# A change to a kernel

A Trainium2 kernel in Tile for eight cores. Each change is traced through the code before it is run; then its result is given, and at the end why.

## The inputs

From the reference program:

~~~python
kernel_name = 'mk_seq_preln_d1_jaxref_r8_60cff7'
_drawn_inputs = setup_float32
def setup_float32(seed: int=0):
    np.random.seed(seed)
    _w = jnp.asarray
    def _L0_attn_setup():
        import jax, jax.numpy as jnp
        import numpy as np
        D_MODEL, D_STATE, BATCH, SEQ_LEN = (128, 64, 4, 512)
        key = jax.random.key(0)
        k1, k2, k3, k4 = jax.random.split(key, 4)
        x = jax.random.normal(k1, (BATCH, SEQ_LEN, D_MODEL), dtype=jnp.float32)
        A = jax.random.normal(k2, (D_STATE, D_STATE), dtype=jnp.float32) * 0.01
        B = jax.random.normal(k3, (D_STATE, D_MODEL), dtype=jnp.float32) * 0.01
        C = jax.random.normal(k4, (D_MODEL, D_STATE), dtype=jnp.float32) * 0.01
        D = jnp.ones((D_MODEL,), dtype=jnp.float32)
        return {'x': x, 'A': A, 'B': B, 'C': C, 'D': D}
    _L0_attn_in = _L0_attn_setup()
    def _L0_ffn_setup():
        import jax, jax.numpy as jnp
        import numpy as np
        B, S, H, F, E = (1, 256, 128, 256, 8)
        def _swiglu(x, wg, wu, wd):
            return jax.nn.silu(x @ wg.T) * (x @ wu.T) @ wd.T
        key = jax.random.key(0)
        ks = jax.random.split(key, 8)
        sc = 1.0 / np.sqrt(H)
        scf = 1.0 / np.sqrt(F)
        return {'hidden_states': jax.random.normal(ks[0], (B, S, H), jnp.float32), 'gate_w': jax.random.normal(ks[1], (E, H), jnp.float32) * sc, 'shared_gate': jax.random.normal(ks[2], (F, H), jnp.float32) * sc, 'shared_up': jax.random.normal(ks[3], (F, H), jnp.float32) * sc, 'shared_down': jax.random.normal(ks[4], (H, F), jnp.float32) * scf, 'r_gate': jax.random.normal(ks[5], (E, F, H), jnp.float32) * sc, 'r_up': jax.random.normal(ks[6], (E, F, H), jnp.float32) * sc, 'r_down': jax.random.normal(ks[7], (E, H, F), jnp.float32) * scf}
    _L0_ffn_in = _L0_ffn_setup()
    _d = {'L0_attn_x': _L0_attn_in['x'], 'L0_attn_A': _L0_attn_in['A'], 'L0_attn_B': _L0_attn_in['B'], 'L0_attn_C': _L0_attn_in['C'], 'L0_attn_D': _L0_attn_in['D'], 'L0_ffn_gate_w': _L0_ffn_in['gate_w'], 'L0_ffn_shared_gate': _L0_ffn_in['shared_gate'], 'L0_ffn_shared_up': _L0_ffn_in['shared_up'], 'L0_ffn_shared_down': _L0_ffn_in['shared_down'], 'L0_ffn_r_gate': _L0_ffn_in['r_gate'], 'L0_ffn_r_up': _L0_ffn_in['r_up'], 'L0_ffn_r_down': _L0_ffn_in['r_down']}
    _x0 = _d['L0_attn_x']
    _d['L0_attn_x'] = jax.random.normal(jax.random.fold_in(jax.random.key(0), 1), (16, 512, 128), dtype=_x0.dtype)
    del _x0
    return _d
def setup_float32(seed=0):
    import zlib
    import numpy as np
    out = dict(_drawn_inputs(seed))
    spreads = {'L0_attn_D': (1.0, 0.2)}
    factors = {'L0_attn_A': 35.827, 'L0_attn_B': 4.788, 'L0_attn_C': 4.686}
    for name, (base, spread) in spreads.items():
        noise = np.random.default_rng([zlib.crc32(name.encode()), seed]).standard_normal(out[name].shape)
        drawn = base * np.exp(spread * noise) if base else spread * noise
        out[name] = jnp.asarray(drawn.astype(out[name].dtype))
    for name, factor in factors.items():
        out[name] = (out[name] * factor).astype(out[name].dtype)
    return out
def setup_inputs():
    return {k: jnp.asarray(v).astype(jnp.bfloat16) for k, v in setup_float32(0).items()}
~~~

## The kernel

This version passes the check below.

~~~python
from concourse import bass, mybir
from concourse.libnrt import (
    PhysicalAddress,
    get_dma_mask_from_physical,
    logical_to_physical_core_id,
)
BF = mybir.dt.bfloat16
F16 = mybir.dt.float16
F32 = mybir.dt.float32
I32 = mybir.dt.int32
AF = mybir.ActivationFunctionType
OP = mybir.AluOpType
AX = mybir.AxisListType
ET = mybir.EngineType
NE = 8
CAP = 64
CORES = 8
SHIFT = 319
BIG = 2048
def input_shard_spec():
    eight = ("core_a", "core_b", "hbm")
    four = ("core_b", "hbm")
    return {"L0_attn_x": (eight, None, None)} | {
        n: (four, None, None) for n in ("L0_ffn_r_gate", "L0_ffn_r_up", "L0_ffn_r_down")}
def phys_of(lg, node):
    return logical_to_physical_core_id(lg % 128, node, trn_type="TRN2")
def die_of(arm):
    rank = arm.logical % CORES
    base = arm.logical - rank
    first = rank - rank % 4
    return rank, base, first, [phys_of(base + first + i, arm.node_id_4) for i in range(4)]
def sent_by(arm):
    return sum(bin(get_dma_mask_from_physical(arm.pa.phys, to)).count("1") for to in die_of(arm)[3])
def kernel(tc, ins, outs):
    nc = tc.nc
    V, S, G, T, Y = nc.vector, nc.scalar, nc.gpsimd, nc.tensor, nc.sync
    x_in = ins["L0_attn_x"]
    out = outs[0]
    with (
        tc.sbuf_pool(name="sb", bufs=1) as sb,
        tc.tile_pool(name="psf", bufs=6, space=bass.MemoryType.PSUM) as psf,
        tc.tile_pool(name="psx", bufs=1, space=bass.MemoryType.PSUM) as psx,
        tc.sbuf_pool(name="rot", bufs=3) as rot,
    ):
        def st(name, shape, dt=BF):
            return sb.tile(shape, dt, name=name, tag=name)
        cnt = [0]
        def ps(dt=F32):
            cnt[0] += 1
            t = psf.tile([128, 512], F32, name=f"ps{cnt[0]}", tag="t")
            return t[:] if dt == F32 else t[:].bitcast(dt)
        x_sb = st("x_sb", [128, 2, 2, 2, 128])
        epst = st("epst", [128, 1], F32)
        G.memset(epst[:], 1e-5)
        warm = st("warm", [128, 1], F32)
        for k, q in ((0, Y), (1, S)):
            q.dma_start(
                out=x_sb[:, k].rearrange("p s j d -> p s (j d)"),
                in_=x_in[:, k * 256:(k + 1) * 256, :].rearrange("s (p j) d -> p s (j d)", j=2),
            )
        S.activation(warm[:], epst[:], AF.Sqrt, bias=epst[:], scale=1.0)
        own = st("own", [128, 2, 3, 256])
        for i, nm in enumerate(("L0_ffn_r_gate", "L0_ffn_r_up")):
            Y.dma_start(out=own[:, :, i], in_=ins[nm][:, :, :].rearrange("e (p j) h -> p e (j h)", j=2))
        Y.dma_start(out=own[:, :, 2], in_=ins["L0_ffn_r_down"][:, :, :].rearrange("e h f -> h e f"))
        Bn = st("Bn", [64, 128])
        Y.dma_start(out=Bn[:], in_=ins["L0_attn_B"][:, :])
        A = ins["L0_attn_A"]
        acol = st("acol", [128, 1])
        Y.dma_start(out=acol[:], in_=bass.AP(getattr(A, "tensor", A), 0, [[0, 2], [65, 64], [1, 1]]))
        Dcol = st("Dcol", [128, 1])
        Y.dma_start(out=Dcol[:], in_=ins["L0_attn_D"][:].rearrange("(p o) -> p o", o=1))
        C = ins["L0_attn_C"]
        Cn = st("Cn", [128, 128])
        Y.dma_start(out=Cn[:].rearrange("p (i c) -> p i c", i=2), in_=bass.AP(getattr(C, "tensor", C), 0, [[64, 128], [0, 2], [1, 64]]))
        gwn = st("gwn", [8, 128])
        Y.dma_start(out=gwn[:], in_=ins["L0_ffn_gate_w"][:, :])
        shr = st("shr", [128, 3, 256])
        for i, nm in enumerate(("L0_ffn_shared_gate", "L0_ffn_shared_up")):
            Y.dma_start(out=shr[:, i], in_=ins[nm][:, :].rearrange("(p j) h -> p (j h)", j=2))
        Y.dma_start(out=shr[:, 2], in_=ins["L0_ffn_shared_down"][:, :])
        mhalf = st("mhalf", [128, 4], F32)
        G.memset(mhalf[:], -0.5)
        ones = st("ones", [128, 128])
        G.memset(ones[:], 1.0)
        onesh = st("onesh", [128, 128], F16)
        G.memset(onesh[:], 1.0)
        CTb = st("CTb", [128, 2, 128])
        identb = st("identb", [128, 128], BF)
        G.affine_select(identb[:], ones[:], [[-1, 128]], OP.is_equal, 0.0, base=0, channel_multiplier=1)
        identh = st("identh", [128, 128], F16)
        G.affine_select(identh[:], onesh[:], [[-1, 128]], OP.is_equal, 0.0, base=0, channel_multiplier=1)
        us = st("us", [128, 128])
        w1 = st("w1", [128, 128])
        eoff = st("eoff", [128, 2, 8])
        ei = st("ei", [128, 2, 8], I32)
        iota = st("iota", [128, 8, CAP], F16)
        iota2 = st("iota2", [128, 8, CAP], F16)
        ioi = st("ioi", [128, 8, CAP], I32)
        npi = st("npi", [128, 1], I32)
        npm = st("npm", [128, 1], F32)
        def consts_late():
            G.memset(CTb[:], 0.0)
            G.affine_select(us[:], ones[:], [[1, 128]], OP.is_gt, 0.0, base=0, channel_multiplier=-1)
            G.affine_select(w1[:], us[:], [[-1, 128]], OP.not_equal, -float(BIG), base=0, channel_multiplier=1)
            G.iota(ei[:], [[0, 2], [256, 8]], base=0, channel_multiplier=0)
            G.tensor_copy(eoff[:], ei[:])
            G.iota(ioi[:], [[256, 8], [1, CAP]], base=-BIG, channel_multiplier=0)
            G.tensor_copy(iota[:], ioi[:])
            G.iota(npi[:], [[0, 1]], base=SHIFT, channel_multiplier=-1)
            G.tensor_copy(npm[:], npi[:])
            G.tensor_scalar(npm[64:128], npm[64:128], float(CAP - 256), None, OP.add)
        class LN:
            def __init__(self, nm, n, src, dst):
                self.n, self.src, self.dst = n, src, dst
                self.stt = st(nm + "st", [128, n, 6], F32)
                self.mv = st(nm + "mv", [128, n, 2], F32)
                self.std = st(nm + "std", [128, n], F32)
                self.rstd = st(nm + "rstd", [128, n], F32)
                self.nb = st(nm + "nb", [128, n], F32)
            def stats(self, *js):
                for j in js:
                    V.bn_stats(self.stt[:, j], self.src(j))
            def aggr(self):
                for j in range(self.n):
                    V.bn_aggr(self.mv[:, j], self.stt[:, j])
            def sqrt(self):
                S.activation(self.std[:], self.mv[:, :, 1], AF.Sqrt, bias=epst[:], scale=1.0)
            def recip(self, nb=True):
                V.reciprocal(self.rstd[:], self.std[:])
                if nb:
                    V.scalar_tensor_tensor(self.nb[:], self.mv[:, :, 0], -1.0, self.rstd[:], OP.mult, OP.mult)
            def rsqrt_pool(self):
                G.tensor_scalar(self.std[:], self.mv[:, :, 1], 1e-5, None, OP.add)
                G.tensor_tensor(self.rstd[:], self.std[:], mhalf[:, 0:self.n], OP.pow)
            def nbias_pool(self):
                G.tensor_tensor(self.nb[:], self.mv[:, :, 0], self.rstd[:], OP.mult)
                G.tensor_scalar(self.nb[:], self.nb[:], -1.0, None, OP.mult)
            def nbias(self):
                V.scalar_tensor_tensor(self.nb[:], self.mv[:, :, 0], -1.0, self.rstd[:], OP.mult, OP.mult)
            def apply(self, j, e):
                if e is S:
                    S.activation(self.dst(j), self.src(j), AF.Identity, bias=self.nb[:, j:j + 1], scale=self.rstd[:, j:j + 1])
                else:
                    e.tensor_scalar(self.dst(j), self.src(j), self.mv[:, j, 0:1], self.rstd[:, j:j + 1], OP.subtract, OP.mult)
        xn = st("xn", [128, 2, 4, 128])
        xnT = st("xnT", [128, 2, 2, 256])
        hT = st("hT", [128, 512])
        smallT = st("smallT", [128, 72])
        diagD = st("diagD", [128, 128])
        BT, gwT = smallT[:, 0:64], smallT[:, 64:72]
        X1 = [psx.tile([128, 512], F32, name=f"X1{s}", tag=f"X1{s}") for s in range(2)]
        x2n = st("x2n", [128, 2, 4, 128])
        x2nT = st("x2nT", [128, 2, 512])
        mine = [st(f"mine{i}", [128, 768]) for i in range(2)]
        Wsh = st("Wsh", [128, 768])
        WG = [st(f"WG{i}", [128, 4, 512]) for i in range(2)]
        WD = [st(f"WD{i}", [128, 4, 256]) for i in range(2)]
        def wgu(e, i, b):
            o = i * 256 + b * 128
            return Wsh[:, o:o + 128] if e == 8 else WG[e % 2][:, e // 2, o:o + 128]
        def wdn(e, b):
            o = b * 128
            return Wsh[:, 512 + o:640 + o] if e == 8 else WD[e % 2][:, e // 2, o:o + 128]
        Dc32 = st("Dc32", [128, 1], F32)
        def x1blk(k, m):
            return X1[k][:, m * 128:(m + 1) * 128]
        stp = {}
        def small_b():
            stp[0] = ps(BF)
            T.transpose(stp[0][:, 0:64], Bn[:], identb[0:64, 0:64])
        def small_b_ev():
            S.copy(BT, stp[0][:, 0:64])
        def small_d():
            G.tensor_copy(Dc32[:], Dcol[:])
            G.tensor_scalar(diagD[:], identb[:], Dc32[:, 0:1], None, OP.mult)
        def small_c():
            stp[1] = ps(BF)
            T.transpose(stp[1][:, 0:128], Cn[:], identb[:])
            T.transpose(stp[1][:, 128:136], gwn[:], identb[0:8, 0:8])
        def small_c_ev():
            S.copy(CTb[0:64, 0], stp[1][0:64, 0:128])
            S.copy(CTb[64:128, 1], stp[1][64:128, 0:128])
            S.copy(gwT, stp[1][:, 128:136])
        def x1_init(k):
            T.matmul(X1[k][:], identb[:], x_sb[:, k].rearrange("p s j d -> p (s j d)"), start=True, stop=False,
                     skip_group_check=True)
        xtp = {}
        def xn_T(k, s):
            tp = xtp[k, s] = ps(BF)
            for j in range(2):
                T.transpose(tp[:, j * 128:(j + 1) * 128], xn[:, k, 2 * s + j], identb[:])
        def xn_ev(k, s, e):
            (S.copy if e is S else V.tensor_copy)(xnT[:, k, s].rearrange("d (p j) -> d j p", j=2),
                                                  xtp[k, s][:, 0:256].rearrange("d (j p) -> d j p", j=2))
        bus = {}
        def bu(k):
            b = bus[k] = ps()
            for s in range(2):
                T.matmul(b[64 * s:64 * s + 64, 0:256], BT, xnT[:, k, s], start=True, stop=True)
        def scan(k, lo=0, hi=256):
            c = k * 256 + lo
            V.tensor_tensor_scan(hT[:, c:k * 256 + hi], acol[:, 0:1].to_broadcast([128, hi - lo]), bus[k][:, lo:hi],
                                 0.0 if c == 0 else hT[:, c - 1:c], OP.mult, OP.add)
        def dmm(k):
            for m in range(4):
                T.matmul(x1blk(k, m), xnT[:, k, m // 2].rearrange("d (p j) -> d j p", j=2)[:, m % 2], diagD[:],
                         start=False, stop=False, skip_group_check=True)
        def cmm(k):
            for j in range(2):
                T.matmul(X1[k][:].rearrange("p (s j d) -> p j s d", s=2, j=2)[:, j],
                         hT[:, k * 256:(k + 1) * 256].rearrange("c (p j) -> c j p", j=2)[:, j],
                         CTb[:], start=False, stop=False, skip_group_check=True)
        hots = st("hots", [128, 4, 2, 8])
        class R:
            def __init__(self, q):
                self.q, self.k, self.s = q, q // 2, q % 2
                self.slh = st(f"slh{q}", [128, 2], F16)
                self.slot = st(f"slot{q}", [128, 2], F32)
                self.sc = st(f"sc{q}", [128, 2], F32)
                self.oh = hots[:, q]
                self.mx = st(f"mx{q}", [128, 2], F32)
                self.th = st(f"th{q}", [128, 2], F32)
                self.srow = st(f"srow{q}", [128, 256], F16)
                self.P = st(f"P{q}", [128, 2, 8 * CAP])
                self.PT = st(f"PT{q}", [128, 4, 256])
        def x2_T(r):
            r.bank = ps()
            for j in range(2):
                T.transpose(r.bank.bitcast(BF)[:, j * 128:(j + 1) * 128], x2n[:, r.k, 2 * r.s + j], identb[:])
        def x2_ev(r, e=S):
            (S.copy if e is S else V.tensor_copy)(x2nT[:, r.k, r.s * 256:(r.s + 1) * 256], r.bank.bitcast(BF)[:, 0:256])
        def logits(r):
            for j in range(2):
                o = r.s * 256 + j * 128
                T.matmul(r.bank[:, 128 + j * 8:136 + j * 8], x2nT[:, r.k, o:o + 128], gwT, start=True, stop=True,
                         skip_group_check=True)
        def top(r):
            V.tensor_reduce(r.mx[:], r.bank[:, 128:144].rearrange("p (j e) -> p j e", j=2), AX.X, OP.max)
        def hot(r):
            V.tensor_tensor(r.oh, r.bank[:, 128:144].rearrange("p (j e) -> p j e", j=2),
                            r.mx[:].unsqueeze(2).to_broadcast([128, 2, 8]), OP.is_equal)
        def score(r):
            S.activation(r.th[:], r.mx[:], AF.Tanh, scale=0.5)
        def cums(r):
            r.cum = r.bank[:, 144:160].rearrange("p (j e) -> p j e", j=2)
            T.matmul(r.cum, identb[:], eoff[:], start=True, stop=False, skip_group_check=True)
            T.matmul(r.cum, w1[:], r.oh, start=False, stop=False, skip_group_check=True)
            T.matmul(r.cum[:, 1], ones[:], r.oh[:, 0], start=False, stop=True, skip_group_check=True)
        def slots(r):
            V.tensor_reduce(r.slot[:], r.cum, AX.X, OP.min)
        def slots_h(r, e):
            e.tensor_copy(r.slh[:], r.slot[:])
        def scores(r, e):
            e.tensor_scalar(r.sc[:], r.th[:], 0.5, 0.5, OP.mult, OP.add)
        full = st("full", [1, 1], I32)
        cnb = {}
        def counts():
            cnb[0] = ps()
            for j in range(2):
                T.matmul(cnb[0][0:1, 0:32], ones[:, 0:1], hots[:, :, j], start=(j == 0), stop=(j == 1), skip_group_check=True)
        def flag():
            V.tensor_reduce(full[:], cnb[0][0:1, 0:32], AX.X, OP.max)
        over = {}
        def load_flag():
            over["n"] = nc.values_load(full[0:1, 0:1], engines=[ET.PE, ET.DVE, ET.Activation, ET.Pool, ET.SP], min_val=0,
                                       max_val=256)
        def mkP(r, j, e=V, dst=None, iota=iota):
            e.tensor_scalar((dst or r.P)[:, j], iota[:].rearrange("p e r -> p (e r)"), r.slot[:, j:j + 1], r.sc[:, j:j + 1],
                            OP.is_equal, OP.mult)
        def srows(r, bank=None):
            r.srp = bank or ps()
            for j in range(2):
                T.matmul(r.srp[:, j * 128:(j + 1) * 128], r.slh[:, j:j + 1].to_broadcast([128, 128]), identh[:],
                         start=True, stop=True)
        def srow_ev(r):
            S.activation(r.srow[:], r.srp[:, 0:256], AF.Identity, bias=npm[:], scale=1.0)
        def mkPT(r, c, e=V, dst=None):
            e.tensor_scalar((dst or r.PT)[:, c], r.srow[:], float(512 * c - BIG + SHIFT), None, OP.is_equal)
        def idle(n):
            tp = ps()
            for _ in range(n):
                T.matmul(tp[:, 0:128], ones[:], ones[:], start=True, stop=True)
        wtp = {}
        def w_T(src, w):
            tp = wtp[w] = ps(BF)
            for i in range(2):
                for j in range(2):
                    o = i * 256 + j * 128
                    T.transpose(tp[:, o:o + 128], src[:, i, j * 128:(j + 1) * 128], identb[:])
            for j in range(2):
                o = 512 + j * 128
                T.transpose(tp[:, o:o + 128], src[:, 2].rearrange("d (q j) -> d j q", j=2)[:, j], identb[:])
        def w_ev(w, dst, lo, hi, e=S):
            (S.copy if e is S else V.tensor_copy)(dst[:, lo:hi], wtp[w][:, lo:hi])
        def share(W, lo, sem):
            for arm in tc.SwitchCoreId([ET.Pool], n=512):
                rank, base, first, peers = die_of(arm)
                for i in range(2):
                    for n in (1, 2, 3, 0):
                        to = peers[(rank + n) % 4]
                        pa = PhysicalAddress.from_phys(to)
                        cc.remote_dma(W[i][:, rank - first], mine[i][:, lo:lo + W[i].shape[2]], remote_sem=cc.sems[sem],
                                      pid=pa.pnc, routing_id=pa.rid, local_sem=cc.sems[6],
                                      dma_engine_mask=get_dma_mask_from_physical(arm.pa.phys, to))
                cc.wait_inc(cc.sems[sem], 2 * sent_by(arm), acquire=[w[:] for w in W])
        recv = [st(f"recv{q}", [128, 8, 256]) for q in range(4)]
        class F:
            o, bank, bank2, bank3, part = "", None, None, None, 4
            def __init__(self, q):
                self.q, self.k, self.s = q, q // 2, q % 2
                self.gu, self.rg, self.ra, self.yps = {}, {}, {}, {}
                self.P, self.PT = r[q].P, r[q].PT
        def gather(f, j):
            if j == 0:
                f.gp = f.bank or ps()
            T.matmul(f.gp, x2n[:, f.k, f.s * 2 + j], f.P[:, j], start=(j == 0), stop=(j == 1))
        def gather_ev(f):
            f.xs = rot.tile([128, 8 * CAP], BF, name=f"xs{f.q}", tag="xs" + f.o, bufs=4)
            S.copy(f.xs[:], f.gp)
        def sh_mm(f):
            f.sp = [ps(), ps()]
            for i in range(2):
                for b in range(2):
                    T.matmul(f.sp[i][:, b * 256:(b + 1) * 256], wgu(8, i, b),
                             x2nT[:, f.k, f.s * 256:(f.s + 1) * 256], start=True, stop=True)
        def sh_silu(f):
            f.sg = rot.tile([128, 512], BF, name=f"sg{f.q}", tag="sg", bufs=2)
            S.activation(f.sg[:], f.sp[0], AF.Silu)
        def sh_mul(f):
            f.sa = rot.tile([128, 512], BF, name=f"sa{f.q}", tag="sa", bufs=2)
            V.tensor_tensor(f.sa[:], f.sg[:], f.sp[1], OP.mult)
        def sh_dn(f):
            for j in range(2):
                for b in range(2):
                    T.matmul(x1blk(f.k, f.s * 2 + j), f.sa[:, b * 256 + j * 128:b * 256 + (j + 1) * 128], wdn(8, b),
                             start=False, stop=False, skip_group_check=True)
        def gu_mm(f, h, i):
            f.gu[h, i] = (f.bank if i == 0 else f.bank3) or ps()
            for e4 in range(4):
                e = 4 * h + e4
                for b in range(2):
                    o = (e4 * 2 + b) * CAP
                    T.matmul(f.gu[h, i][:, o:o + CAP], wgu(e, i, b), f.xs[:, e * CAP:(e + 1) * CAP], start=True, stop=True)
        def silu_table():
            S.activation(warm[:], epst[:], AF.Silu)
        def gu_silu(f, h):
            f.rg[h] = rot.tile([128, 512], BF, name=f"rg{f.q}{h}", tag="rg" + f.o, bufs=16)
            S.activation(f.rg[h][:], f.gu[h, 0], AF.Silu)
        def gu_mul(f, h):
            f.ra[h] = rot.tile([128, 512], BF, name=f"ra{f.q}{h}", tag="ra" + f.o, bufs=16)
            V.tensor_tensor(f.ra[h][:], f.rg[h][:], f.gu[h, 1], OP.mult)
        def dn_mm(f, h):
            if h == 0 or f.part == 2:
                f.yp = f.bank2 or ps()
            for c in (2 * h, 2 * h + 1):
                for b in range(2):
                    for e2 in range(2):
                        o = ((c % 2 * 2 + e2) * 2 + b) * CAP
                        T.matmul(f.yp[64 * e2:64 * e2 + 64, c * 128:(c + 1) * 128], f.ra[h][:, o:o + CAP],
                                 wdn(2 * c + e2, b), start=(b == 0), stop=(b == 1), skip_group_check=True)
            f.yps[2 * h // f.part] = f.yp
        def y_ev(f, h=0):
            if h == 0:
                f.y = rot.tile([128, 512], BF, name=f"y{f.q}", tag="y" + f.o, bufs=4)
            lo, hi = h * f.part * 128, (h + 1) * f.part * 128
            S.copy(f.y[:, lo:hi], f.yps[h][:, lo:hi])
        def ungather(f, h=0):
            for c in range(h * f.part, (h + 1) * f.part):
                for j in range(2):
                    T.matmul(x1blk(f.k, f.s * 2 + j), f.PT[:, c, j * 128:(j + 1) * 128], f.y[:, c * 128:(c + 1) * 128],
                             start=False, stop=(c == 3), skip_group_check=True)
        def fin(f):
            S.copy(recv[f.q][:, 0], X1[f.k][:, f.s * 256:(f.s + 1) * 256])
        def overflow():
            banks = ps(), ps(), ps()
            V.tensor_copy(iota2[:], iota[:])
            with tc.For_i(0, 256 // CAP - 1, 1):
                V.tensor_scalar(iota2[:], iota2[:], float(CAP), None, OP.add)
                for q in range(4):
                    V.tensor_scalar(r[q].srow[:], r[q].srow[:], -float(CAP), None, OP.add)
                    f = F(q)
                    f.o, f.q = "o", f"o{q}"
                    f.bank, f.bank2, f.bank3 = banks
                    f.P = rot.tile([128, 2, 8 * CAP], BF, name=f"Po{q}", tag="Po", bufs=1)
                    f.PT = rot.tile([128, 4, 256], BF, name=f"PTo{q}", tag="PTo", bufs=1)
                    for j in range(2):
                        mkP(r[q], j, V, f.P, iota2)
                    for c in range(4):
                        mkPT(r[q], c, V, f.PT)
                    for j in range(2):
                        gather(f, j)
                    gather_ev(f)
                    for h in range(2):
                        for i in range(2):
                            gu_mm(f, h, i)
                        gu_silu(f, h)
                        gu_mul(f, h)
                        dn_mm(f, h)
                    y_ev(f)
                    ungather(f)
        l1 = [LN(f"l1{k}", 4, lambda m, k=k: x_sb[:, k, m // 2, m % 2], lambda m, k=k: xn[:, k, m]) for k in range(2)]
        l2 = [LN(f"l2{q}", 2, lambda j, q=q: x1blk(q // 2, q % 2 * 2 + j), lambda j, q=q: x2n[:, q // 2, q % 2 * 2 + j])
              for q in range(4)]
        r = [R(q) for q in range(4)]
        f = [F(q) for q in range(4)]
        f[3].part = 2
        with tc.collective(replica_groups=[list(range(8))], shared_outs=[r[:] for r in recv] + [w[:] for w in WG + WD], sems=8) as cc:
            with tc.manual_schedule(engines={ET.PE, ET.DVE, ET.Activation, ET.Pool}):
                idle(12)
                consts_late()
                x1_init(0)
                l1[0].stats(0, 1, 2, 3)
                x1_init(1)
                l1[0].aggr()
                l1[1].stats(2, 3)
                w_T(own[:, 1], 1)
                l1[0].sqrt()
                l1[0].recip(False)
                l1[0].nbias()
                l1[0].apply(2, V)
                small_b()
                w_T(own[:, 0], 0)
                l1[0].apply(3, S)
                l1[0].apply(0, V)
                l1[0].apply(1, V)
                small_b_ev()
                w_ev(1, mine[1], 0, 512, S)
                small_d()
                l1[1].stats(0, 1)
                xn_T(0, 1)
                xn_T(0, 0)
                l1[1].aggr()
                idle(2)
                xn_ev(0, 1, S)
                xn_ev(0, 0, V)
                small_c()
                l1[1].sqrt()
                idle(2)
                w_ev(0, mine[0], 512, 768, V)
                w_ev(1, mine[1], 512, 768, S)
                bu(0)
                l1[1].recip(False)
                small_c_ev()
                dmm(0)
                l1[1].nbias()
                l1[1].apply(0, G)
                scan(0)
                idle(3)
                l1[1].apply(1, S)
                w_T(shr, 2)
                w_ev(0, mine[0], 0, 512, S)
                l1[1].apply(3, V)
                l1[1].apply(2, V)
                cmm(0)
                w_ev(2, Wsh, 512, 768, V)
                w_ev(2, Wsh, 0, 512, S)
                xn_T(1, 0)
                share(WG, 0, 4)
                xn_T(1, 1)
                l2[0].stats(0, 1)
                idle(10)
                xn_ev(1, 0, S)
                l2[0].aggr()
                xn_ev(1, 1, S)
                share(WD, 512, 5)
                l2[1].stats(0, 1)
                l2[0].sqrt()
                bu(1)
                silu_table()
                l2[1].aggr()
                dmm(1)
                l2[0].recip(False)
                l2[1].rsqrt_pool()
                l2[0].apply(1, V)
                idle(10)
                l2[0].apply(0, V)
                scan(1, 0, 128)
                x2_T(r[0])
                idle(7)
                l2[0].nbias()
                scan(1, 128, 256)
                x2_ev(r[0], S)
                l2[1].nbias_pool()
                l2[1].apply(1, V)
                logits(r[0])
                cmm(1)
                top(r[0])
                l2[1].apply(0, S)
                sh_mm(f[0])
                hot(r[0])
                l2[2].stats(0, 1)
                score(r[0])
                x2_T(r[1])
                scores(r[0], G)
                l2[2].aggr()
                cums(r[0])
                l2[3].stats(0, 1)
                idle(5)
                x2_ev(r[1], S)
                l2[2].rsqrt_pool()
                sh_silu(f[0])
                slots(r[0])
                l2[3].aggr()
                logits(r[1])
                sh_mm(f[1])
                mkP(r[0], 0, V)
                mkP(r[0], 1, V)
                gather(f[0], 0)
                sh_mul(f[0])
                sh_silu(f[1])
                slots_h(r[0], G)
                gather(f[0], 1)
                l2[2].nbias_pool()
                idle(2)
                top(r[1])
                gather_ev(f[0])
                l2[3].rsqrt_pool()
                hot(r[1])
                srows(r[0])
                l2[2].apply(0, V)
                sh_dn(f[0])
                score(r[1])
                sh_mul(f[1])
                srow_ev(r[0])
                cums(r[1])
                gu_mm(f[0], 1, 0)
                l2[2].apply(1, S)
                gu_mm(f[0], 0, 1)
                slots(r[1])
                scores(r[1], V)
                gu_mm(f[0], 0, 0)
                gu_silu(f[0], 1)
                slots_h(r[1], V)
                mkP(r[1], 0, V)
                mkPT(r[0], 1, G)
                gu_mm(f[0], 1, 1)
                mkP(r[1], 1, V)
                gu_silu(f[0], 0)
                x2_T(r[2])
                gather(f[1], 0)
                gu_mul(f[0], 1)
                mkPT(r[0], 2, G)
                x2_ev(r[2], S)
                gather(f[1], 1)
                sh_dn(f[1])
                gu_mul(f[0], 0)
                gather_ev(f[1])
                logits(r[2])
                sh_mm(f[2])
                mkPT(r[0], 3, G)
                top(r[2])
                gu_mm(f[1], 0, 0)
                hot(r[2])
                score(r[2])
                l2[3].apply(0, V)
                sh_silu(f[2])
                dn_mm(f[0], 0)
                scores(r[2], V)
                mkPT(r[0], 0, G)
                l2[3].apply(1, V)
                dn_mm(f[0], 1)
                gu_silu(f[1], 0)
                sh_mul(f[2])
                cums(r[2])
                gu_mm(f[1], 1, 0)
                y_ev(f[0])
                l2[3].nbias_pool()
                gu_mm(f[1], 0, 1)
                slots(r[2])
                mkP(r[2], 1, V)
                gu_silu(f[1], 1)
                x2_T(r[3])
                ungather(f[0])
                gu_mul(f[1], 0)
                sh_dn(f[2])
                x2_ev(r[3], V)
                fin(f[0])
                gu_mm(f[1], 1, 1)
                slots_h(r[2], V)
                mkP(r[2], 0, V)
                logits(r[3])
                srows(r[2])
                srows(r[1])
                top(r[3])
                gather(f[2], 0)
                srow_ev(r[2])
                hot(r[3])
                gu_mul(f[1], 1)
                gather(f[2], 1)
                srow_ev(r[1])
                cums(r[3])
                counts()
                mkPT(r[2], 0, V)
                dn_mm(f[1], 0)
                gather_ev(f[2])
                mkPT(r[2], 1, V)
                mkPT(r[1], 0, G)
                mkPT(r[2], 3, V)
                dn_mm(f[1], 1)
                mkPT(r[1], 2, V)
                score(r[3])
                flag()
                mkPT(r[1], 3, V)
                gu_mm(f[2], 0, 1)
                slots(r[3])
                mkPT(r[2], 2, V)
                y_ev(f[1])
                scores(r[3], V)
                gu_mm(f[2], 0, 0)
                mkPT(r[1], 1, G)
                slots_h(r[3], V)
                mkP(r[3], 0, V)
                gu_mm(f[2], 1, 1)
                mkP(r[3], 1, V)
                gu_silu(f[2], 0)
                gu_mm(f[2], 1, 0)
                gather(f[3], 0)
                gu_silu(f[2], 1)
                gather(f[3], 1)
                gu_mul(f[2], 0)
                ungather(f[1])
                gather_ev(f[3])
                gu_mul(f[2], 1)
                dn_mm(f[2], 0)
                fin(f[1])
                gu_mm(f[3], 0, 0)
                dn_mm(f[2], 1)
                gu_silu(f[3], 0)
                gu_mm(f[3], 1, 0)
                srows(r[3])
                y_ev(f[2])
                gu_mm(f[3], 0, 1)
                gu_mm(f[3], 1, 1)
                gu_silu(f[3], 1)
                gu_mul(f[3], 0)
                ungather(f[2])
                srow_ev(r[3])
                gu_mul(f[3], 1)
                sh_mm(f[3])
                fin(f[2])
                dn_mm(f[3], 0)
                mkPT(r[3], 2, V)
                sh_silu(f[3])
                mkPT(r[3], 0, V)
                mkPT(r[3], 1, V)
                dn_mm(f[3], 1)
                mkPT(r[3], 3, V)
                y_ev(f[3], 0)
                sh_mul(f[3])
                y_ev(f[3], 1)
                ungather(f[3], 0)
                ungather(f[3], 1)
                sh_dn(f[3])
                fin(f[3])
            def deliver():
                for arm in tc.SwitchCoreId([ET.Pool, ET.SP], n=512):
                    rank = arm.logical % CORES
                    base = arm.logical - rank
                    node = arm.node_id_4
                    dst = phys_of(base, node)
                    cc.wait_inc(cc.sems[6], 4 * sent_by(arm), acquire_for_writing=[m[:] for m in mine], block_collective=True)
                    if rank:
                        pa = PhysicalAddress.from_phys(dst)
                        mask = get_dma_mask_from_physical(arm.pa.phys, dst)
                        for q in (0, 1, 2, 3):
                            cc.remote_dma(recv[q][:, rank], recv[q][:, 0], remote_sem=cc.sems[7 if q == 3 and rank > 3 else q],
                                          pid=pa.pnc, routing_id=pa.rid, dma_engine_mask=mask)
                    else:
                        lanes = [0] + [bin(get_dma_mask_from_physical(phys_of(base + c, node), dst)).count("1")
                                       for c in range(1, CORES)]
                        ov = out[:, :, :].rearrange("(r s) (k p j) d -> k s p r (j d)", s=2, k=2, j=2)
                        for q in (0, 1, 2, 3):
                            for n, (lo, hi) in enumerate([(0, 4), (4, 8)] if q == 3 else [(0, 8)]):
                                cc.wait_inc(cc.sems[7 if n else q], sum(lanes[lo:hi]), acquire=[recv[q][:, max(lo, 1):hi]])
                                Y.dma_start(out=ov[q // 2, q % 2][:, lo:hi], in_=recv[q][:, lo:hi])
            load_flag()
            with tc.If(over["n"] > CAP) as more:
                overflow()
                for q in range(4):
                    S.copy(recv[q][:, 0], X1[q // 2][:, q % 2 * 256:(q % 2 + 1) * 256])
                deliver()
            with more.Else():
                deliver()
~~~

## The check

Each version is built for the chip and then run in the instruction-level simulator with its race detector on. The run must end, and the outputs must be finite and agree with the reference within bounds. A version can fail by a data race, a semaphore race, a deadlock, NaN or inf, wrong values, a read of memory that it has not written, or a refusal by the build. The simulator fills memory that was never written with NaN and refuses most reads of bytes that still belong to an earlier tile. Tile gives a tile its slot at its first write; tiles of one tag take their slots in the order in which the code first writes them, while other ready work may be reordered; a deadlock over slots is found when the kernel is built.

## Change 1, to the kernel above

~~~diff
--- before.py
+++ after.py
@@ -414,105 +414,102 @@
                 x1_init(1)
                 l1[0].aggr()
                 l1[1].stats(2, 3)
-                w_T(own[:, 1], 1)
+                w_T(own[:, 0], 0)
                 l1[0].sqrt()
                 l1[0].recip(False)
                 l1[0].nbias()
                 l1[0].apply(2, V)
                 small_b()
-                w_T(own[:, 0], 0)
+                w_T(own[:, 1], 1)
                 l1[0].apply(3, S)
                 l1[0].apply(0, V)
-                l1[0].apply(1, V)
+                l1[1].stats(0, 1)
+                l1[0].apply(1, S)
+                small_d()
+                xn_T(0, 1)
+                l1[1].aggr()
                 small_b_ev()
+                xn_T(0, 0)
+                xn_ev(0, 1, V)
+                l1[1].sqrt()
+                small_c()
+                xn_ev(0, 0, S)
+                idle(3)
+                l1[1].recip(False)
                 w_ev(1, mine[1], 0, 512, S)
-                small_d()
-                l1[1].stats(0, 1)
-                xn_T(0, 1)
-                xn_T(0, 0)
-                l1[1].aggr()
+                l1[1].apply(1, V)
+                l1[1].apply(0, G)
+                bu(0)
+                l1[1].apply(2, V)
+                dmm(0)
+                small_c_ev()
+                l1[1].nbias()
+                scan(0)
                 idle(2)
-                xn_ev(0, 1, S)
-                xn_ev(0, 0, V)
-                small_c()
-                l1[1].sqrt()
-                idle(2)
+                w_ev(0, mine[0], 0, 512, S)
+                xn_T(1, 0)
+                w_ev(1, mine[1], 512, 768, V)
+                cmm(0)
+                xn_ev(1, 0, S)
                 w_ev(0, mine[0], 512, 768, V)
-                w_ev(1, mine[1], 512, 768, S)
-                bu(0)
-                l1[1].recip(False)
-                small_c_ev()
-                dmm(0)
-                l1[1].nbias()
-                l1[1].apply(0, G)
-                scan(0)
-                idle(3)
-                l1[1].apply(1, S)
+                share(WG, 0, 4)
                 w_T(shr, 2)
-                w_ev(0, mine[0], 0, 512, S)
-                l1[1].apply(3, V)
-                l1[1].apply(2, V)
-                cmm(0)
-                w_ev(2, Wsh, 512, 768, V)
-                w_ev(2, Wsh, 0, 512, S)
-                xn_T(1, 0)
-                share(WG, 0, 4)
+                l1[1].apply(3, S)
+                l2[0].stats(0, 1)
+                share(WD, 512, 5)
+                l2[0].aggr()
                 xn_T(1, 1)
-                l2[0].stats(0, 1)
-                idle(10)
-                xn_ev(1, 0, S)
-                l2[0].aggr()
-                xn_ev(1, 1, S)
-                share(WD, 512, 5)
+                w_ev(2, Wsh, 512, 768, S)
+                idle(9)
                 l2[1].stats(0, 1)
                 l2[0].sqrt()
+                xn_ev(1, 1, S)
+                l2[0].recip(False)
+                l2[1].aggr()
+                silu_table()
+                l2[0].apply(0, V)
                 bu(1)
-                silu_table()
-                l2[1].aggr()
+                l2[1].rsqrt_pool()
                 dmm(1)
-                l2[0].recip(False)
-                l2[1].rsqrt_pool()
                 l2[0].apply(1, V)
-                idle(10)
-                l2[0].apply(0, V)
+                l2[0].nbias()
                 scan(1, 0, 128)
                 x2_T(r[0])
-                idle(7)
-                l2[0].nbias()
+                idle(8)
                 scan(1, 128, 256)
                 x2_ev(r[0], S)
+                w_ev(2, Wsh, 0, 512, S)
                 l2[1].nbias_pool()
-                l2[1].apply(1, V)
+                l2[1].apply(0, V)
                 logits(r[0])
                 cmm(1)
                 top(r[0])
-                l2[1].apply(0, S)
+                l2[1].apply(1, S)
+                hot(r[0])
                 sh_mm(f[0])
-                hot(r[0])
                 l2[2].stats(0, 1)
                 score(r[0])
+                l2[2].aggr()
                 x2_T(r[1])
                 scores(r[0], G)
-                l2[2].aggr()
+                l2[3].stats(0, 1)
                 cums(r[0])
-                l2[3].stats(0, 1)
+                l2[2].rsqrt_pool()
                 idle(5)
                 x2_ev(r[1], S)
-                l2[2].rsqrt_pool()
-                sh_silu(f[0])
                 slots(r[0])
                 l2[3].aggr()
+                sh_silu(f[0])
+                mkP(r[0], 0, V)
                 logits(r[1])
                 sh_mm(f[1])
-                mkP(r[0], 0, V)
                 mkP(r[0], 1, V)
+                sh_mul(f[0])
                 gather(f[0], 0)
-                sh_mul(f[0])
+                slots_h(r[0], G)
                 sh_silu(f[1])
-                slots_h(r[0], G)
                 gather(f[0], 1)
                 l2[2].nbias_pool()
-                idle(2)
                 top(r[1])
                 gather_ev(f[0])
                 l2[3].rsqrt_pool()
@@ -520,138 +517,138 @@
                 srows(r[0])
                 l2[2].apply(0, V)
                 sh_dn(f[0])
+                sh_mul(f[1])
                 score(r[1])
-                sh_mul(f[1])
+                cums(r[1])
                 srow_ev(r[0])
-                cums(r[1])
-                gu_mm(f[0], 1, 0)
+                gu_mm(f[0], 0, 0)
+                gu_mm(f[0], 0, 1)
                 l2[2].apply(1, S)
-                gu_mm(f[0], 0, 1)
                 slots(r[1])
                 scores(r[1], V)
-                gu_mm(f[0], 0, 0)
-                gu_silu(f[0], 1)
+                gu_mm(f[0], 1, 0)
                 slots_h(r[1], V)
+                gu_silu(f[0], 0)
                 mkP(r[1], 0, V)
-                mkPT(r[0], 1, G)
+                mkPT(r[0], 0, G)
+                x2_T(r[2])
                 gu_mm(f[0], 1, 1)
                 mkP(r[1], 1, V)
-                gu_silu(f[0], 0)
-                x2_T(r[2])
+                gu_silu(f[0], 1)
                 gather(f[1], 0)
+                gu_mul(f[0], 0)
+                mkPT(r[0], 3, G)
+                gather(f[1], 1)
+                x2_ev(r[2], S)
+                sh_dn(f[1])
                 gu_mul(f[0], 1)
-                mkPT(r[0], 2, G)
-                x2_ev(r[2], S)
-                gather(f[1], 1)
-                sh_dn(f[1])
-                gu_mul(f[0], 0)
                 gather_ev(f[1])
                 logits(r[2])
                 sh_mm(f[2])
-                mkPT(r[0], 3, G)
+                mkPT(r[0], 2, G)
                 top(r[2])
+                l2[3].apply(1, V)
                 gu_mm(f[1], 0, 0)
+                score(r[2])
+                sh_silu(f[2])
                 hot(r[2])
-                score(r[2])
-                l2[3].apply(0, V)
-                sh_silu(f[2])
                 dn_mm(f[0], 0)
                 scores(r[2], V)
-                mkPT(r[0], 0, G)
-                l2[3].apply(1, V)
+                l2[3].apply(0, V)
+                mkPT(r[0], 1, G)
                 dn_mm(f[0], 1)
                 gu_silu(f[1], 0)
                 sh_mul(f[2])
                 cums(r[2])
+                y_ev(f[0])
+                x2_T(r[3])
+                l2[3].nbias_pool()
                 gu_mm(f[1], 1, 0)
-                y_ev(f[0])
-                l2[3].nbias_pool()
-                gu_mm(f[1], 0, 1)
                 slots(r[2])
+                mkP(r[2], 0, V)
+                sh_dn(f[2])
+                x2_ev(r[3], S)
+                gu_mm(f[1], 1, 1)
+                gu_silu(f[1], 1)
+                slots_h(r[2], V)
                 mkP(r[2], 1, V)
-                gu_silu(f[1], 1)
-                x2_T(r[3])
-                ungather(f[0])
-                gu_mul(f[1], 0)
-                sh_dn(f[2])
-                x2_ev(r[3], V)
-                fin(f[0])
-                gu_mm(f[1], 1, 1)
-                slots_h(r[2], V)
-                mkP(r[2], 0, V)
                 logits(r[3])
                 srows(r[2])
+                gather(f[2], 0)
+                top(r[3])
+                gu_mul(f[1], 1)
+                score(r[3])
+                gather(f[2], 1)
+                srow_ev(r[2])
+                ungather(f[0])
+                scores(r[3], V)
+                gather_ev(f[2])
+                hot(r[3])
+                mkPT(r[2], 1, V)
+                mkPT(r[2], 0, V)
+                cums(r[3])
+                mkPT(r[2], 2, V)
+                counts()
+                fin(f[0])
+                gu_mm(f[1], 0, 1)
+                mkPT(r[2], 3, V)
+                slots(r[3])
+                flag()
+                gu_mm(f[2], 0, 0)
+                mkP(r[3], 1, V)
+                gu_mm(f[2], 0, 1)
+                mkP(r[3], 0, V)
+                gu_silu(f[2], 0)
+                gu_mm(f[2], 1, 1)
+                gu_mul(f[1], 0)
+                gu_mm(f[2], 1, 0)
                 srows(r[1])
-                top(r[3])
-                gather(f[2], 0)
-                srow_ev(r[2])
-                hot(r[3])
-                gu_mul(f[1], 1)
-                gather(f[2], 1)
-                srow_ev(r[1])
-                cums(r[3])
-                counts()
-                mkPT(r[2], 0, V)
-                dn_mm(f[1], 0)
-                gather_ev(f[2])
-                mkPT(r[2], 1, V)
-                mkPT(r[1], 0, G)
-                mkPT(r[2], 3, V)
-                dn_mm(f[1], 1)
-                mkPT(r[1], 2, V)
-                score(r[3])
-                flag()
-                mkPT(r[1], 3, V)
-                gu_mm(f[2], 0, 1)
-                slots(r[3])
-                mkPT(r[2], 2, V)
-                y_ev(f[1])
-                scores(r[3], V)
-                gu_mm(f[2], 0, 0)
-                mkPT(r[1], 1, G)
-                slots_h(r[3], V)
-                mkP(r[3], 0, V)
-                gu_mm(f[2], 1, 1)
-                mkP(r[3], 1, V)
-                gu_silu(f[2], 0)
-                gu_mm(f[2], 1, 0)
                 gather(f[3], 0)
                 gu_silu(f[2], 1)
+                gu_mul(f[2], 0)
                 gather(f[3], 1)
-                gu_mul(f[2], 0)
+                srow_ev(r[1])
+                dn_mm(f[1], 0)
+                gu_mul(f[2], 1)
+                gather_ev(f[3])
+                dn_mm(f[1], 1)
+                mkPT(r[1], 0, G)
+                dn_mm(f[2], 0)
+                mkPT(r[1], 2, V)
+                mkPT(r[1], 3, V)
+                y_ev(f[1])
+                dn_mm(f[2], 1)
+                mkPT(r[1], 1, V)
+                slots_h(r[3], V)
+                gu_mm(f[3], 0, 0)
+                y_ev(f[2])
                 ungather(f[1])
-                gather_ev(f[3])
-                gu_mul(f[2], 1)
-                dn_mm(f[2], 0)
-                fin(f[1])
-                gu_mm(f[3], 0, 0)
-                dn_mm(f[2], 1)
                 gu_silu(f[3], 0)
                 gu_mm(f[3], 1, 0)
+                fin(f[1])
+                gu_mm(f[3], 0, 1)
+                gu_silu(f[3], 1)
+                sh_mm(f[3])
+                gu_mul(f[3], 0)
+                gu_mm(f[3], 1, 1)
+                sh_silu(f[3])
+                ungather(f[2])
+                gu_mul(f[3], 1)
                 srows(r[3])
-                y_ev(f[2])
-                gu_mm(f[3], 0, 1)
-                gu_mm(f[3], 1, 1)
-                gu_silu(f[3], 1)
-                gu_mul(f[3], 0)
-                ungather(f[2])
+                dn_mm(f[3], 0)
+                fin(f[2])
+                sh_mul(f[3])
                 srow_ev(r[3])
-                gu_mul(f[3], 1)
-                sh_mm(f[3])
-                fin(f[2])
-                dn_mm(f[3], 0)
+                dn_mm(f[3], 1)
+                y_ev(f[3], 0)
+                mkPT(r[3], 1, V)
+                sh_dn(f[3])
+                y_ev(f[3], 1)
+                mkPT(r[3], 0, V)
+                mkPT(r[3], 3, V)
                 mkPT(r[3], 2, V)
-                sh_silu(f[3])
-                mkPT(r[3], 0, V)
-                mkPT(r[3], 1, V)
-                dn_mm(f[3], 1)
-                mkPT(r[3], 3, V)
-                y_ev(f[3], 0)
-                sh_mul(f[3])
-                y_ev(f[3], 1)
                 ungather(f[3], 0)
                 ungather(f[3], 1)
-                sh_dn(f[3])
                 fin(f[3])
             def deliver():
                 for arm in tc.SwitchCoreId([ET.Pool, ET.SP], n=512):
@@ -670,10 +667,13 @@
                         lanes = [0] + [bin(get_dma_mask_from_physical(phys_of(base + c, node), dst)).count("1")
                                        for c in range(1, CORES)]
                         ov = out[:, :, :].rearrange("(r s) (k p j) d -> k s p r (j d)", s=2, k=2, j=2)
-                        for q in (0, 1, 2, 3):
-                            for n, (lo, hi) in enumerate([(0, 4), (4, 8)] if q == 3 else [(0, 8)]):
-                                cc.wait_inc(cc.sems[7 if n else q], sum(lanes[lo:hi]), acquire=[recv[q][:, max(lo, 1):hi]])
-                                Y.dma_start(out=ov[q // 2, q % 2][:, lo:hi], in_=recv[q][:, lo:hi])
+                        with tc.manual_schedule(engines={ET.SP}):
+                            for q, cuts in zip((0, 1, 2, 3), ((0, 2, 4, 8), (0, 4, 8), (0, 4, 8), (0, 1, 4, 8))):
+                                for lo, hi in zip(cuts, cuts[1:]):
+                                    if hi > 1:
+                                        far = q == 3 and lo == 4
+                                        cc.wait_inc(cc.sems[7 if far else q], sum(lanes[lo:hi]), acquire=[recv[q][:, max(lo, 1):hi]])
+                                    Y.dma_start(out=ov[q // 2, q % 2][:, lo:hi], in_=recv[q][:, lo:hi])
             load_flag()
             with tc.If(over["n"] > CAP) as more:
                 overflow()
~~~

### Trace

1. The hunks, in order.
 - Front part of the manual schedule: `w_T(own[:, 0], 0)` and `w_T(own[:, 1], 1)` swap, `l1[0].apply(1)` moves to S, and `xn_T`, `xn_ev`, `w_ev`, `share`, `small_*` and `idle` move. This touches tag "t" (6 banks), `mine`, `Wsh`, `xn`, `xnT` and Pool order.
 - Middle: the `l2`, `R` and `F` calls for groups 0 to 3 are reordered, some with another engine. This touches tag "t", X1[0], X1[1], `P`, `PT` and `srow`.
 - `deliver`, rank 0: the output is cut into more pieces inside a manual schedule of SP. Cuts are (0,2,4,8), (0,4,8), (0,4,8), (0,1,4,8). This touches sems 0 to 3 and 7, `recv` and `out`.

2. Front part: does each read have its writer before it? `xn_T(0, 1)` reads xn[2], xn[3], and `apply(2, V)` and `apply(3, S)` precede it. `xn_T(0, 0)` follows `apply(0, V)` and `apply(1, S)`, and the S form needs `nb`, written by `l1[0].nbias()` above. For k=1, `apply(1, V)`, `apply(0, G)`, `apply(2, V)` need only `mv` and `rstd`, and `apply(3, S)` follows `l1[1].nbias()`. `xn_T(1, 1)` follows applies 2 and 3. The Pool apply reads `x_sb`, which is SBUF, so it is legal for Pool.

3. Do the shares send finished bytes? `share(WG, 0, 4)` reads mine[0:512]; `w_ev(1, mine[1], 0, 512, S)` and `w_ev(0, mine[0], 0, 512, S)` precede it. `share(WD, 512, 5)` follows both 512:768 copies. The first expert matmul that reads WG is `gu_mm(f[0], 0, 0)`, far behind the Pool wait that acquires WG. `Wsh` is complete at `w_ev(2, Wsh, 0, 512, S)`, before `sh_mm(f[0])`.

4. PSUM tag "t" has six slots, and with four engines in fixed order a seventh live tile could close a cycle. Live tiles by hand:
 - After `xn_T(0, 0)`: w0, w1, x01, x00 make 4. At `bu(0)`: w0, w1, c, bu0 make 4.
 - At `idle(8)`: w2, bu1, bank r0, idle make 4.
 - At `sh_mm(f[1])`: sp1 of f0, bank r1 and two new make 4, then gather f0 after `sh_mul(f[0])` makes 4.
 - Around f[0]: gu(0,1), gu(1,1), bank r2, gather f1 make 4.
 - At `dn_mm(f[0], 0)`: bank r2, sp1 of f2, gu f1(0,0), yp make 4.
 - The late `gu_mm(f[1], 0, 1)` meets bank r3 and counts, so 3.
 - At `gather(f[3], 0)`: gu2(0,1), gu2(1,1), gu2(1,0), srows r1, gather f3 make 5.
 - At the end: sp pair of f3, gu(0,1), gu(1,1) and then srows and yp stay at or below 5.
 The peak is 5 of 6, so no cycle over slots.

5. Are the group orders complete? `gather(f[2], 0)` has `mkP(r[2], 0)` and `mkP(r[2], 1)` before it. `srows(r[2])` follows `slots_h(r[2], V)`. `gu_mul(f[1], 0)` follows `gu_silu(f[1], 0)` and `gu_mm(f[1], 0, 1)`; `dn_mm(f[1], 0)` comes later still. `ungather(f[0])` follows Pool's PT chunks 0, 3, 2, 1 and `y_ev(f[0])`. `ungather(f[1])` follows chunks 0, 2, 3, 1. `y_ev(f[3], 0)` follows `dn_mm(f[3], 0)`, and the ungather of f[3] follows chunks 1, 0, 3, 2. `slots_h(r[3], V)` comes before `srows(r[3])`.

6. X1 carries the residual and is also read by the second norm. Could a shared-expert add land before a read? `sh_dn(f[0])` follows both l2[0] applies, `sh_dn(f[1])` follows both of l2[1], and `sh_dn(f[2])` follows `l2[2].apply(1, S)`. l2[3] applies precede `sh_dn(f[3])` and `ungather(f[3])`. Each `fin` comes after its ungather and `sh_dn`. `sh_dn(f[3])` now stands before `ungather(f[3], ...)`; addition order alone changes, and `x1_init` alone uses start=True in those banks.

7. Tag "sa" has 2 buffers: sa of f2 is written after `sh_dn(f[0])`, sa of f3 after `sh_dn(f[1])`. Tags "xs", "y", "rg" and "ra" have enough for every tile of the main pass.

8. `deliver`. Senders: `remote_sem=cc.sems[7 if q == 3 and rank > 3 else q]`. So for q=0, ranks 1 to 7 all increment sems[0]; for q=1 and q=2 likewise sems[1] and sems[2]; only q=3 divides ranks 1 to 3 (sem 3) from 4 to 7 (sem 7).

9. Receiver, q=0, first trip: lo=0, hi=2, `cc.wait_inc(cc.sems[0], sum(lanes[0:2]), acquire=[recv[0][:, 1:2]])`, a wait for lanes[1], the amount rank 1 contributes. Then `Y.dma_start` reads recv[0][:, 0:2]. Second trip: sum(lanes[2:4]), acquires 2:4. Last trip: sum(lanes[4:8]), acquires 4:8. Does anything tie the first lanes[1] increments to rank 1? Seven cores run independently, and nothing between them orders their deliveries. If other ranks land first, their increments can meet the first wait while rank 1's slice is still in flight. Several lanes of different senders can even mix. The Trainium skill's DMA page warns of precisely this: where DMAs in flight share a semaphore, a partial count does not say which one's bytes have landed.

10. The earlier code waited for the sum over all seven senders on sems 0 to 2, where no mixture can satisfy the count early. That property is gone for q=0, q=1 and q=2. For q=1, the first trip waits sum(lanes[0:4]) and increments of ranks 4 to 7 can help fill it.

11. q=3: (0,1) has no wait, and recv[3][:, 0] is written locally by `fin(f[3])`, or by S.copy in the overflow branch; Tile tracks that. (1,4) waits on sem 3 for ranks 1 to 3, (4,8) has lo == 4, so `far` selects sem 7. Both are whole sums of their senders, so this group is sound. The SP manual order keeps the waits in code order, which does not distinguish senders.

12. Weighing. No slot cycle, missing writer or illegal operand was found. The totals over each semaphore still match, so no hang is expected. The fault is partial waits on sems 0, 1, 2 that increments of different cores can meet. It is ambiguous on every schedule, since no order between senders exists, while the stale read of `recv` that follows is only possible on some. The forecast is a semaphore race, met first at the (0,2) wait of q=0; a data race on `recv` is the next likeliest report.

Verdict before the run: it fails with a semaphore race (chance of passing: 5 in 100).

### Result

The version failed with a semaphore race.

~~~text
concourse.bass_interp.WorkerRaceCondition: Worker process crashed during simulation: 1 (exit code 1)
Worker 1 raised bass_rust.SemaphoreRace: SP (I-38627) waits for semaphore $101 collective_0_88 >= 16, which can be met by core 4 (I-14211) (incremented it to 8), core 7 (I-14206) (incremented it to 16) and also by core 3 (I-14254) (incremented it to 56): on hardware the wait may pass after either.
~~~

## Trying a fix

Steps 9 and 10 found it: SP's `>= 16` on `collective_0_88`, likely the `(0, 2)` wait, is met by cores 4 and 7 (8, then 16), while core 3's increment reaches 56. Each wait on sems 0 to 2 must count all senders; no spare slot exists in `sems=8`.

~~~diff
--- before.py
+++ after.py
@@ -669,5 +669,5 @@
                         ov = out[:, :, :].rearrange("(r s) (k p j) d -> k s p r (j d)", s=2, k=2, j=2)
                         with tc.manual_schedule(engines={ET.SP}):
-                            for q, cuts in zip((0, 1, 2, 3), ((0, 2, 4, 8), (0, 4, 8), (0, 4, 8), (0, 1, 4, 8))):
+                            for q, cuts in zip((0, 1, 2, 3), ((0, 1, 8), (0, 1, 8), (0, 1, 8), (0, 1, 4, 8))):
                                 for lo, hi in zip(cuts, cuts[1:]):
                                     if hi > 1:
~~~

For q 0 to 2 the local row leaves without a remote wait, and the one remaining wait counts `lanes[1:8]`, all seven senders. Sems 3 and 7 already count whole sender sets. Totals and the SP order are kept, with nine output DMAs, one fewer than before. The risk left is a fault in the large reordering that this report hid; a recount of tag "t" stays within six tiles. Chance of passing: 88 in 100.

The patched version passed the check.

The pass confirms that counting all seven remote senders before any remote row of q = 0, 1 or 2 leaves clears the race; the patched version was not run on a chip. It cures the fault. It gives up the split of the remote rows for q below 3, while row 0 still leaves early. "likely the `(0, 2)` wait" is a guess: it needs `lanes[1]` to be 16, and the masks are not printed.

## Why change 1 failed

A partial count on a semaphore that several cores raise, with nothing ordering their increments, does not identify its sender; the code and the message show this. Before the change, each of sems 0 to 2 had one wait, for the sum over all its senders.

On a chip the failing version can store a slice of `recv` that has not landed. The Trainium skill's page on DMA bandwidth and descriptors describes stale data from DMAs in flight that share a semaphore.

The trace in hindsight. The forecast was right. Steps 8 to 10 decided it.

Step 3 is false in "the Pool wait that acquires WG": that `wait_inc` has no `block_collective` and executes nothing on Pool; later accesses of WG wait for the count.

Step 4 lists "sp pair of f3, gu(0,1), gu(1,1)" together; `gu_mul(f[3], 0)` reads gu(0,1) before `gu_mm(f[3], 1, 1)`, so only three are live there.

The patched version keeps the reordered schedule and the q=3 cuts, and it passed with both, which settles those doubts for the check. Whether the stale read of `recv` would also be reported as a data race was not tried.

To carry over. When one wait on a semaphore raised by several cores is cut into partial waits, check that each wait counts everything its semaphore can receive by then, or that every increment it does not count is ordered after the wait or after the increments that it counts; otherwise one sender's increments can release a read of another sender's slice.
